# A change to a kernel

A Trainium2 kernel in raw Bass. Each change is traced through the code before it is run; then its result is given, and at the end why.

## The inputs

From the reference program:

~~~python
kernel_name = 'mk_gps_d2_gnn_r8_40cd40'
~~~

The reference program's inputs, by name, type and shape:

~~~text
x: float32 [1250, 512]
src: int32 [40000]
dst: int32 [40000]
edge_attr_8: float32 [40000, 8]
L0_gnn_Wq: float32 [512, 512]
L0_gnn_bq: float32 [512]
L0_gnn_Wk: float32 [512, 512]
L0_gnn_bk: float32 [512]
L0_gnn_Wv: float32 [512, 512]
L0_gnn_bv: float32 [512]
L0_gnn_Wo: float32 [512, 512]
L0_gnn_bo: float32 [512]
L0_gnn_ln_att_g: float32 [512]
L0_gnn_ln_att_b: float32 [512]
L0_gnn_ln_ff_g: float32 [512]
L0_gnn_ln_ff_b: float32 [512]
L0_gnn_W1: float32 [1024, 512]
L0_gnn_b1: float32 [1024]
L0_gnn_W2: float32 [512, 1024]
L0_gnn_b2: float32 [512]
L0_mix_Wq: float32 [512, 8, 64]
L0_mix_bq: float32 [8, 64]
L0_mix_Wk: float32 [512, 8, 64]
L0_mix_bk: float32 [8, 64]
L0_mix_Wv: float32 [512, 8, 64]
L0_mix_bv: float32 [8, 64]
L0_mix_Wo: float32 [8, 64, 512]
L0_mix_bo: float32 [512]
L0_mix_ln1_scale: float32 [512]
L0_mix_ln1_bias: float32 [512]
L0_mix_W1: float32 [512, 256]
L0_mix_b1: float32 [256]
L0_mix_W2: float32 [256, 512]
L0_mix_b2: float32 [512]
L0_mix_ln2_scale: float32 [512]
L0_mix_ln2_bias: float32 [512]
L0_ffn_ln_g: float32 [512]
L0_ffn_ln_b: float32 [512]
L0_ffn_Wq: float32 [512, 512]
L0_ffn_Wk: float32 [512, 512]
L0_ffn_Wv: float32 [512, 512]
L0_ffn_Wo: float32 [512, 512]
L0_ffn_qn_g: float32 [64]
L0_ffn_kn_g: float32 [64]
L0_ffn_gate_W: float32 [512, 8]
L0_ffn_gate_b: float32 [8]
L0_ffn_W1: float32 [8, 512, 256]
L0_ffn_b1: float32 [8, 256]
L0_ffn_W2: float32 [8, 256, 512]
L0_ffn_b2: float32 [8, 512]
L1_gnn_W_gcn: float32 [512, 512]
L1_gnn_b_gcn: float32 [512]
L1_gnn_W_dense: float32 [512, 512]
L1_gnn_b_dense: float32 [512]
L1_mix_w_qkv: float32 [1536, 512]
L1_mix_w_proj: float32 [512, 512]
L1_mix_b_proj: float32 [512]
L1_mix_w_q: float32 [8, 64]
L1_mix_w_k: float32 [8, 64]
L1_ffn_w_q: float32 [512, 512]
L1_ffn_keys: float32 [8, 256, 2, 32]
L1_ffn_weight_down_embed: float32 [8192, 512]
L1_ffn_weight_up_embed: float32 [8192, 512]
~~~

## The kernel

This version passes the check below. Parts that the changes do not touch are left out, as marked.

~~~python
from contextlib import ExitStack
import concourse.bass as bass
from concourse import mybir
ALU = mybir.AluOpType
ACT = mybir.ActivationFunctionType
AX_X = mybir.AxisListType.X
F32 = mybir.dt.float32
I32 = mybir.dt.int32
U32 = mybir.dt.uint32
BF16 = mybir.dt.bfloat16
F16 = mybir.dt.float16
KEY_HIGH = 2048.0
NODES = 1250
TP = 125
TILES = NODES // TP
C = 512
KC = C // 128
HEADS = 8
DH = C // HEADS
PAIRS = HEADS // 2
# ... lines 21 to 29 left out
UP = 4
ROW = HEADS + 1
# ... lines 32 to 36 left out
KEYS = 256
# ... lines 38 to 46 left out
SLOT = 5120
def gps_two_layers(nc, d):
    ctx = ExitStack()
    with ctx:
        def sem(name):
            return ctx.enter_context(nc.semaphore(name))
        TOP = 53200
        arena = ctx.enter_context(nc.sbuf_tensor("arena", [128, TOP], F32))
        banks = ctx.enter_context(nc.psum_tensor("banks", [128, 8 * BANK], F32))
        class Space:
            def __init__(self, at, end):
                self.at, self.end = at, end
            def take(self, n):
                self.at += n
                assert self.at <= self.end, (self.at, self.end)
                return arena[:, self.at - n:self.at]
        def bank(b, n=1):
            return banks[:, b * BANK:(b + n) * BANK]
# ... lines 65 to 68 left out
        def chunks(flat, n=TP, k=KC):
            return flat[:, 0:k * n].rearrange("p (k n) -> p k n", k=k)
        def tok(t, n=1):
            return slice(t * TP, (t + n) * TP)
        X = rows(arena[:, 0:SLOT])
        XN = rows(arena[:, SLOT:2 * SLOT])
        slot = [arena[:, (2 + i) * SLOT:(3 + i) * SLOT] for i in range(4)]
        BIG = 6 * SLOT
# ... lines 77 to 79 left out
        ones = const.take(128)
# ... lines 81 to 84 left out
        kept = const.take(32)
# ... lines 86 to 95 left out
        s_x = sem("x_loaded")
# ... lines 97 to 101 left out
        def link(dve, ins):
            steps["dve"] += 1
            ins.then_inc(s_dve, 1)
            dve.wait_ge(s_dve, steps["dve"])
# ... lines 106 to 163 left out
        def spread(eng, dst, src, s):
            eng.dma_start(dst[0:EVEN], src[0:EVEN]).then_inc(s, 16)
            eng.dma_start(dst[EVEN:TP], src[EVEN:TP]).then_inc(s, 16)
# ... lines 167 to 172 left out
        KEYS_AT = TOP - 4 * UP * EP
# ... lines 174 to 176 left out
        ATT_TURN = TILES + 1
# ... lines 178 to 217 left out
        s_row = sem("key_rows_copied")
# ... lines 219 to 239 left out
        def copy_bias(act, i, row):
            act.wait_ge(s_bias_in, i + 1)
            nc.scalar.activation(row[0:TP, :], bias_bank(i)[0:TP, :], ACT.Copy).then_inc(s_bias_out, 1)
        def const_pool(pool):
            nc.gpsimd.memset(zeros, 0.0).then_inc(s_const, 1)
            nc.gpsimd.memset(ident, 0.0)
            nc.gpsimd.memset(ones, 1.0).then_inc(s_table1, 1)
# ... lines 247 to 289 left out
        def table_zeroed(eng):
            eng.wait_ge(s_table0, ZEROED_FIRST)
            eng.wait_ge(s_table1, ZEROED_REST)
        def key_rows_act(act):
            act.wait_ge(s_keyT, 2)
            nc.scalar.activation(keysT[:, 0:4 * EP], bank(2), ACT.Copy)
            nc.scalar.activation(keysT[:, 4 * EP:KEY_BLOCKS * EP], bank(4)[:, 0:EP], ACT.Copy).then_inc(s_keyT, 1)
            act.wait_ge(s_wide, 1)
            nc.scalar.activation(keyrow[1][1][0:EP, (UP - 1) * EP:UP * EP], bank(5)[0:EP, 0:EP],
                                 ACT.Copy).then_inc(s_row, 1)
# ... lines 300 to 309 left out
        def spread_line(pe, h):
            if h >= 1:
                pe.wait_ge(s_row, h + 1)
            for i in range(UP):
                last = spread_key(line_bank(h)[:, EP * i:EP * (i + 1)], UP * h + 1 + i)
            last.then_inc(s_wide, 1)
        def copy_row(act, h):
            n, half = divmod(h, 2)
# ... lines 318 to 322 left out
            nc.scalar.activation(keyrow[n % 2][half][0:EP, :], line_bank(h)[0:EP, :], ACT.Copy).then_inc(s_row, 1)
# ... lines 324 to 367 left out
        def mark(dve, n):
            nexts = odd_next[0:UP - 1] + [odd_next[UP - 1 + n % 2]]
            dve.wait_ge(s_row, 2 * n + 2)
            def row(c, m):
                if c == 0:
                    return keyrow[(n + 1) % 2][1][0:EP, (UP - 1) * EP:UP * EP]
                half, at = divmod(c - 1, UP)
                return keyrow[n % 2][half][0:EP, at * EP:(at + m) * EP]
            for k in range(UP):
                c = TC * n + 2 * k
                if k == UP - 1:
                    dve.wait_ge(s_row, 2 * n + 3)
# ... lines 380 to 415 left out
        def sum_repeats(pe, n):
            nexts = odd_next[0:UP - 1] + [odd_next[UP - 1 + n % 2]]
            def part(c):
# ... lines 419 to 431 left out
        def weight_part(act, w, first):
# ... lines 433 to 435 left out
            nc.scalar.activation(by_part[0:EP, span, w], (vals, rest)[w > 0][0:EP, span], ACT.Copy).then_inc(s_part, 1)
# ... lines 437 to 485 left out
        def edges_pool(pool):
# ... lines 487 to 489 left out
            for c in range(USED):
# ... lines 491 to 494 left out
                if c >= 2:
                    pool.wait_ge(s_scat[c % 2], 16 * (c // 2))
# ... lines 497 to 503 stand in the diff
        def count_columns_dve(dve):
            link(dve, nc.vector.scalar_tensor_tensor(out=away[0:EP, 0:USED], in0=key[0:EP, 0:USED], scalar=SOON_KEY,
# ... lines 506 to 525 left out
        def table_filled(eng):
            eng.wait_ge(s_scat[0], 16 * -(-USED // 2))
            eng.wait_ge(s_scat[1], 16 * (USED // 2))
# ... lines 529 to 536 left out
        bq_m, bk_m, bv_m, bo_m, b2_m = (space.take(C) for _ in range(5))
# ... lines 538 to 552 left out
        m_ev = sem("mix_projection_read")
# ... lines 554 to 576 left out
        def mix_dve(dve):
# ... lines 578 to 583 left out
            dve.wait_ge(s_x, 32)
            ln_stats_dve(dve, X, 1e-5, between=between)
            for t in range(TILES):
                normalize(XN[0:TP, t, :], X[0:TP, t, :], t).then_inc(s_xn, 1)
            dve.wait_ge(s_bias_out, MIX_BIASES)
            for t in range(TILES):
                for j, (row, b) in enumerate(((q_m, bq_m), (k_m, bk_m), (v_m, bv_m))):
# ... lines 591 to 594 left out
                    nc.vector.tensor_tensor(row[0:TP, :], bank(2 + n % 2)[0:TP, :], b[0:TP, :],
                                            ALU.add).then_inc(m_ev, 1)
                dve.wait_ge(m_ev, 3 * t + 3)
# ... lines 598 to 672 left out
        def mix_act(act):
            for t in range(TILES + 1):
                if t < TILES:
# ... lines 676 to 678 left out
                    nc.scalar.activation(xT_m[t % 2], chunks(bank(0)[:, :], TP), ACT.Copy).then_inc(m_xT, 1)
# ... lines 680 to 685 left out
                if t >= 1:
                    act.wait_ge(m_tq, t)
                    nc.scalar.activation(qT_m[:, :, tok(t - 1)], chunks(bank(5)[:, :], TP), ACT.Copy).then_inc(m_qT, 1)
# ... lines 689 to 691 left out
            for t in range(TILES):
                act.wait_ge(m_ta, t + 1)
                if t >= 2:
                    act.wait_ge(m_wo, t - 1)
# ... lines 696 to 701 stand in the diff
                if t >= 2:
                    act.wait_ge(m_f1, t - 1)
                nc.scalar.activation(xT_m[t % 2], chunks(bank(t % 2)[:, :], TP), ACT.Copy).then_inc(m_hT, 1)
# ... lines 705 to 720 left out
        def mix_pe(pe):
# ... lines 722 to 737 left out
            for t in range(TILES):
# ... lines 739 to 744 left out
                for j, w in enumerate((wq_m, wk_m, wv_m)):
                    n = 3 * t + j
                    if n >= 2:
                        pe.wait_ge(m_ev, n - 1)
# ... lines 749 to 760 left out
            def num_den(t):
                if t >= 2:
                    pe.wait_ge(m_att, t - 1)
                for j in range(PAIRS):
# ... lines 765 to 768 left out
                for j in range(PAIRS):
                    last = nc.tensor.matmul(bank(2)[0:TP, 0:8], qT_m[:, j, tok(t)],
                                            ks_m[:, 8 * j:8 * j + 8], start=(j == 0), stop=(j == PAIRS - 1))
# ... lines 772 to 777 left out
            num_den(0)
# ... lines 779 to 787 stand in the diff
                pe.wait_ge(m_aT, t + 1)
                if t >= 2:
                    pe.wait_ge(m_h, t - 1)
# ... lines 791 to 796 stand in the diff
                if t >= 2:
# ... lines 798 to 813 left out
            for t in range(TILES):
                spread_line(pe, 2 * (FF_TURN + t))
                if t + 2 < TILES:
                    turn_h(t + 2)
                spread_line(pe, 2 * (FF_TURN + t) + 1)
# ... lines 819 to 824 left out
                if t >= 1:
# ... lines 826 to 831 stand in the diff
        space = Space(BUF, TOP)
# ... lines 833 to 837 left out
        kept_g = Space(space.at, TOP)
        part_max = kept_g.take(3 * TILES * HEADS)
        shift_g = kept_g.take(TILES * HEADS)
        shiftT = kept_g.take(NODES // 2).bitcast(BF16)
# ... lines 842 to 844 left out
        assert kept_g.at <= KEYS_AT
        wo_g = chunks(kept_g.take(KC * C), C)
        MARGIN = 40.0
        CH = [(0, 512), (512, 1024), (1024, NODES)]
        MAX_UNITS = [(t, j, a, b) for t in range(TILES) for j in range(PAIRS) for a, b in CH]
        g_s = sem("gnn_row_scores_ready")
        g_mx = sem("gnn_partial_maxima_ready")
        g_shift = sem("gnn_shift_step")
# ... lines 853 to 863 stand in the diff
        fold = Space(TOP - 2 * KC * C - KC * KEYS, TOP)
        right_w, down_w = chunks(fold.take(KC * C), C), chunks(fold.take(KC * KEYS), KEYS)
        left_w = chunks(fold.take(KC * C), C)
        wqd_out = left_w.rearrange("p k n -> p (k n)")[:, 0:KC * KEYS]
        aq_out = left_w.rearrange("p k n -> p (k n)")[:, KC * KEYS:KC * KEYS + KC * HEADS]
# ... lines 869 to 886 stand in the diff
                if t >= 1:
                    dve.wait_ge(z_turned, t)
                normalize(z_g[0:TP, :], XN[0:TP, t, :], t, kept_mean, kept_rstd).then_inc(z_rows, 1)
            def finish(t):
# ... lines 891 to 893 left out
                link(dve, nc.vector.tensor_tensor(X[0:TP, t, :], X[0:TP, t, :], h, ALU.add))
# ... lines 895 to 898 left out
            for t in range(TILES):
                if t + 1 < TILES:
                    finish(t + 1)
                for j, (row, b) in enumerate(((q_g[0:TP, :], bq_g), (k_g[0:TP, :], bk_g), (V_g[0:TP, t, :], bv_g))):
# ... lines 903 to 905 left out
                    nc.vector.tensor_tensor(row, bank(2 + j)[0:TP, :], b[0:TP, :], ALU.add).then_inc(g_ev, 1)
# ... lines 907 to 942 left out
        def gnn_act(act):
# ... lines 944 to 956 left out
            for t in range(TILES):
# ... lines 958 to 966 left out
                nc.scalar.activation(kT_g[:, :, tok(t)], chunks(bank(6)[:, :], TP), ACT.Copy).then_inc(g_qkT, 1)
# ... lines 968 to 977 left out
        def gnn_pe(pe):
            pe.wait_ge(s_wg, 16 * 3)
            def turn(t):
# ... lines 981 to 984 left out
            def after(t):
                pe.wait_ge(g_ev, 3 * t + 2)
# ... lines 987 to 995 left out
            for t in range(TILES):
                pe.wait_ge(z_cols, t + 1)
                for j, w in enumerate((wq_g, wk_g, wv_g)):
                    if t >= 1:
                        pe.wait_ge(g_ev, 3 * t - 2 + j)
# ... lines 1001 to 1015 left out
            pe.wait_ge(g_ev, 3 * TILES)
            pe.wait_ge(s_group, TURNS)
            pe.wait_ge(s_need, 3)
            for u, (t, j, a, b) in enumerate(MAX_UNITS):
                if u >= 4:
                    pe.wait_ge(g_mx, u - 3)
                for e in range(2):
                    last = nc.tensor.matmul(bank(2 * (u % 4) + e)[0:TP, 0:b - a],
                                            qT_g[64 * e:64 * e + 64, j, tok(t)], kT_g[64 * e:64 * e + 64, j, a:b],
# ... lines 1025 to 1030 left out
            last.then_inc(g_shift, 1)
            leave_stage(pe, "PE")
# ... lines 1033 to 1042 stand in the diff
        psum_g = [space.take(PAIRS * 2 * CHUNK).rearrange("p (j n) -> p j n", j=PAIRS) for _ in range(2)]
        w1_most, w1_last = arena[:, 30600:30600 + 3 * HID], space.take(HID)
        w1_g = [w1_most[:, k * HID:(k + 1) * HID] for k in range(3)] + [w1_last]
        space = Space(33792, SMALL)
        ring = [space.take(CHUNK * ROW).rearrange("p (n w) -> p n w", w=ROW) for _ in range(RING)]
# ... lines 1048 to 1054 stand in the diff
        P_g = [space.take(4 * CHUNK) for _ in range(PRING)]
        rden = space.take(CHUNK)
        s_tab = [sem(f"table_block_loaded_{i}") for i in range(RING)]
# ... lines 1058 to 1063 left out
        a_sum = sem("att_weights_summed")
        a_pv = sem("att_values_added")
        a_raw = sem("att_values_copied")
        a_den = sem("att_denominators_ready")
        a_r = sem("att_inverses_ready")
        a_bc = sem("att_inverses_spread")
        a_at = sem("att_values_divided")
        a_ca = sem("att_counts_gathered")
        a_ct = sem("att_counts_transposed")
# ... lines 1073 to 1143 stand in the diff
                t = 2 * c + u
                dve.wait_ge(a_wo, t + 1)
                nc.vector.tensor_tensor(XN[0:TP, t, :], bank(3)[0:TP, :], XN[0:TP, t, :], ALU.add).then_inc(a_x1, 1)
                if t >= 1:
# ... lines 1148 to 1164 stand in the diff
                dve.wait_ge(a_e, m + 1)
# ... lines 1166 to 1185 stand in the diff
                add(CHUNKS - 1, u)
# ... lines 1187 to 1213 stand in the diff
                nc.scalar.activation(plain_g[i % 2][0:TP, :], edge_block(i)[0:TP, :, HEADS], ACT.Copy,
                                     accum_out=degree_parts[0:TP, CHUNKS * b + c:CHUNKS * b + c + 1]).then_inc(a_ca, 1)
            def count_out(i):
                act.wait_ge(a_ct, i + 1)
                if i >= 2:
                    act.wait_ge(s_adj[i % 2], 32 * (i // 2))
                nc.scalar.activation(count_g[i % 2][0:TP, :, :],
# ... lines 1221 to 1247 stand in the diff
                for s in range(2):
                    for e in range(2):
                        nc.tensor.matmul(bank(at + e)[0:TP, CHUNK * s:CHUNK * (s + 1)],
                                         kT_g[64 * e:64 * e + 64, 2 * h + s, tok(b)],
                                         qT_g[64 * e:64 * e + 64, 2 * h + s, sources(c)],
                                         start=(s == 0), stop=False, skip_group_check=True)
                for s in range(2):
                    for e in range(2):
                        last = nc.tensor.matmul(bank(at + e)[0:TP, CHUNK * s:CHUNK * (s + 1)],
                                                pick[64 * e:64 * e + 64, 2 * (2 * h + s) + e, :],
                                                shiftT[64 * e:64 * e + 64, sources(c)],
# ... lines 1259 to 1267 stand in the diff
                        head = 2 * (2 * h + s) + e
                        last = nc.tensor.matmul(
# ... lines 1270 to 1276 stand in the diff
                if i >= 1:
                    pe.wait_ge(a_cc, i)
                for u in range(2):
# ... lines 1280 to 1299 stand in the diff
                    j = 2 * half + v
                    last = nc.tensor.matmul(bank(3)[:, CHUNK * v:CHUNK * (v + 1)], pick8[:, 128 * j:128 * (j + 1)],
                                            rden, start=True, stop=True)
                last.then_inc(a_bc, 1)
            def out(c, u):
                pe.wait_ge(a_at, 2 * c + 2)
                if u == 1:
                    pe.wait_ge(a_x1, 2 * c + 1)
# ... lines 1308 to 1336 stand in the diff
                unused_products(bank(4)[:, 0:C // 2], wo_g[:, 0, 0:C // 2], 1)
            for u in range(2):
                out(CHUNKS - 1, u)
                unused_products(bank(4)[:, 0:C // 2], wo_g[:, 0, 0:C // 2], 1)
            leave_stage(pe, "PE")
        space = Space(BUF, TOP)
# ... lines 1343 to 1356 left out
        def ff_dve(dve):
# ... lines 1358 to 1362 left out
                normalize(z_f[0:TP, :], XN[0:TP, t, :], t).then_inc(z_rows, 1)
            z(0)
# ... lines 1365 to 1370 stand in the diff
                    z(t + 3)
                dve.wait_ge(f_o, t + 1)
                nc.vector.tensor_tensor(X[0:TP, t, :], bank(6 + t % 2)[0:TP, :], X[0:TP, t, :],
                                        ALU.add).then_inc(f_x, 1)
                if t >= 1:
                    dve.wait_ge(f_x, t)
                    gather_stats(X, t - 1)
# ... lines 1378 to 1409 left out
        def ff_pe(pe):
            pe.wait_ge(s_wf, 16 * 7)
            def turn(t):
# ... lines 1413 to 1468 left out
        def fold_sp(sp):
            for w, n in ((left_w, "L1_mix_WqT"), (right_w, "L1_ffn_wqT"), (down_w, "L1_ffn_down")):
                sp.dma_start(w.rearrange("p k n -> p (k n)"), d[n]).then_inc(s_fw[1], 16)
            sp.dma_start(wq_col, d["L1_mix_w_q"]).then_inc(s_fw[1], 16)
            sp.wait_ge(f_step, 8)
            sp.dma_start(d["aq"], aq_out).then_inc(s_fold, 16)
            sp.dma_start(d["wqd"], wqd_out).then_inc(s_fold, 16)
        def fold_dve(dve):
            dve.wait_ge(s_fw[1], 16 * 4)
            link(dve, nc.vector.memset(wq_diag, 0.0))
            nc.vector.tensor_copy(wq_diag.rearrange("p k h -> p (k h)")[0:64, 0:KC * HEADS:10], wq_col[0:64, :])
            nc.vector.tensor_copy(wq_diag.rearrange("p k h -> p (k h)")[64:128, 1:KC * HEADS:10],
                                  wq_col[64:128, :]).then_inc(f_step, 1)
        def fold_part(dst, m, left, right):
            for k in range(KC):
# ... lines 1484 to 1508 stand in the diff
                fold_part(bank(5)[:, m * HEADS:(m + 1) * HEADS], m, left_w, wq_diag)
            for m in range(KC):
# ... lines 1511 to 1516 left out
            last.then_inc(f_step, 1)
        def fold_query_act(act):
            act.wait_ge(f_step, 7)
            nc.scalar.activation(aq_out, bank(5)[:, 0:KC * HEADS], ACT.Copy)
            nc.scalar.activation(wqd_out, banks[:, 6 * BANK:8 * BANK], ACT.Copy,
                                 scale=1.0 / (1.0 + 1e-5) ** 0.5).then_inc(f_step, 1)
        def ffn_dve(dve):
            ln_stats_dve(dve, X, 1e-5, gathered=True)
# ... lines 1525 to 1531 left out
            def z(t):
                if t >= 1:
                    dve.wait_ge(z_turned, Z_FFN + t)
                normalize(z_c[0:TP, :], X[0:TP, t, :], t, root=root).then_inc(z_rows, 1)
# ... lines 1536 to 1623 left out
        def ffn_pe(pe):
            def turn_qk(t):
                for which in range(2):
                    pe.wait_ge(c_n, 2 * t + which + 1)
                    if t == 0:
                        pe.wait_ge(f_step, 8)
# ... lines 1630 to 1632 left out
            def turn(t):
# ... lines 1634 to 1770 left out
        def causal_act(act):
            act.wait_ge(s_fold, 16 * 4)
# ... lines 1773 to 1781 left out
            def copies(p, i):
# ... lines 1783 to 1785 left out
                for e in range(2):
                    n = block_at(p) + 2 * i + e
                    act.wait_ge(b_tp, n + 1)
                    nc.scalar.activation(
                        pT_c[e][0:TP, b0:b1, :], bank(4 + e)[0:TP, 0:128 * (b1 - b0)]
                        .rearrange("p (b n) -> p b n", n=128)[:, :, 0:TP], ACT.Copy).then_inc(b_pt, 1)
            def values_out(t):
                act.wait_ge(b_pv, values_at(PAIRS * (t + 1)))
                nc.scalar.activation(aT_c, chunks(bank(6)[:, :], TP), ACT.Copy).then_inc(b_act, 1)
            def inverses(t):
                act.wait_ge(b_pe, 4 * t + TURNED)
                nc.scalar.activation(rT_c[0:HEADS, 0:TP], bank(7)[0:HEADS, 0:TP], ACT.Copy).then_inc(b_act, 1)
# ... lines 1798 to 1819 left out
        def causal_pe(pe):
# ... lines 1821 to 1831 left out
            def turn(p, i):
# ... lines 1833 to 1867 left out
            def out(t):
                pe.wait_ge(b_dve, 3 * t + SCALED)
                for m in range(KC):
                    for k in range(KC):
                        last = nc.tensor.matmul(bank(7)[:, m * TP:(m + 1) * TP], wo_f[:, k, m * 128:(m + 1) * 128],
                                                aT_c[:, k, :], start=(k == 0), stop=(k == KC - 1))
                last.then_inc(b_pe, 1)
# ... lines 1875 to 1912 left out
        EXPERT_END = BUF + 2 * KC * C + 1852
# ... lines 1914 to 2074 left out
        late = Space(EXPERT_END, TOP)
# ... lines 2076 to 2301 left out
        def l1_pe(pe):
# ... lines 2303 to 2314 left out
            for r in range(2):
# ... lines 2316 to 2318 left out
                for j, (a, b) in enumerate(CH):
                    for k in range(KC):
                        last = nc.tensor.matmul(bank(5 + j)[32 * k:32 * k + HEADS, 0:b - a], logit_w[r][:, k, :],
                                                xnT[:, k, a:b], start=True, stop=True, tile_position=(0, 32 * k),
                                                skip_group_check=True)
# ... lines 2324 to 2465 left out
        def last_dve(dve):
# ... lines 2467 to 2559 left out
            def sums(t):
# ... lines 2561 to 2563 left out
                inverse = nc.vector.reciprocal(rsum_p[t % 2][0:TP, :], rsum_p[t % 2][0:TP, :])
                if t < TILES - 1:
                    inverse.then_inc(p_dv, 1)
# ... lines 2567 to 2577 left out
            def add(t):
                dve.wait_ge(p_o, t + 1)
                nc.vector.tensor_tensor(X[0:TP, t, :], bank(3)[0:TP, :], X[0:TP, t, :], ALU.add).then_inc(p_dv, 1)
# ... lines 2581 to 2601 left out
            for half in range(2):
                dve.wait_ge(p_e, masks(TILES - 1) + half)
# ... lines 2604 to 2611 left out
        def last_act(act):
# ... lines 2613 to 2617 left out
            def copy_rows(t):
# ... lines 2619 to 2621 left out
                nc.scalar.activation(zT_p[t % 2], chunks(bank(0), TP), ACT.Copy).then_inc(p_zT, 1)
            def copy_queries(t):
# ... lines 2624 to 2626 left out
                nc.scalar.activation(qT_p[t % 2], chunks(bank(1), TP, 2), ACT.Copy, scale=bn_scale).then_inc(p_qT, 1)
# ... lines 2628 to 2630 left out
            def mark_largest(t):
                act.wait_ge(p_ps, compared(t))
                nc.scalar.activation(largest_p[t % 2][0:TP, :], largest_p[t % 2][0:TP, :], ACT.Relu,
                                     bias=ones[0:TP, 0:1]).then_inc(p_e, 1)
            def scale_tile(t):
# ... lines 2636 to 2638 left out
                nc.scalar.activation(y_p[0:TP, :], tile_bank(t), ACT.Copy, scale=dinv[0:TP, t:t + 1]).then_inc(p_ao, 1)
            def copy_out(t):
# ... lines 2641 to 2643 left out
                nc.scalar.activation(o_p[0:TP, :], bank(3)[0:TP, :], ACT.Copy).then_inc(p_ao, 1)
# ... lines 2645 to 2738 left out
            def out(t):
                pe.wait_ge(p_gw, t + 1)
                project(bank(3)[0:TP, :], chunks(gwT_p, TP, 2), up_p, k=2).then_inc(p_o, 1)
# ... lines 2742 to 2825 left out
            last_pe(pe)
# ... lines 2827 to 2832 stand in the diff
    d["l1_bias"] = nc.dram_tensor("l1_bias", (1, C), F32).ap()
def lay_out(a):
# ... lines 2835 to 2845 left out
    o = {"x": np.ascontiguousarray(a["x"].reshape(TILES, TP, C).transpose(1, 0, 2)).reshape(TP, TILES * C),
         "src": by_column(np.concatenate([a["src"], np.arange(PADS, dtype=a["src"].dtype)])),
         "dst": by_column(np.concatenate([a["dst"], np.full(PADS, NODES, a["dst"].dtype)])),
# ... lines 2849 to 2901 left out
~~~

## The check

Each version is built for the chip and then run in the instruction-level simulator with its race detector on. The run must end, and the outputs must be finite and agree with the reference within bounds. A version can fail by a data race, a semaphore race, a deadlock, NaN or inf, wrong values, a read of memory that it has not written, or a refusal by the build. The simulator fills memory that was never written with NaN and refuses most reads of bytes that still belong to an earlier tile.

## Change 1, to the kernel above

~~~diff
--- before.py
+++ after.py
@@ -497,7 +497,7 @@
                 pool.indirect_dma_start(
                     d["table"], bass.IndirectOffsetOnAxis(ap=cell[0:EP, c:c + 1].bitcast(U32), axis=0),
                     vals[0:EP, c * ROW:(c + 1) * ROW], None, compute_op=ALU.add).then_inc(s_scat[c % 2], 16)
-        SOON_TILES = 8
+        SOON_TILES = 5
         SOON_KEY = float(SOON_TILES * TP * NODES + 1)
         ALL_EVEN, ALL_ODD = 16 * -(-USED // 2), 16 * (USED // 2)
         needed_even, needed_odd = (pairs_needed[0:1, 2 + v:3 + v].bitcast(U32) for v in range(2))
@@ -696,6 +696,8 @@
                 nc.scalar.activation(xT_m[t % 2], chunks(bank(4)[:, :], TP), ACT.Copy).then_inc(m_aT, 1)
                 for half in range(2):
                     copy_row(act, 2 * (ATT_TURN + t) + half)
+                if 0 <= t - FOLD_FROM <= KC:
+                    fold_dense_act(act, t - FOLD_FROM)
             ln_stats_act(act)
             def hT(t):
                 act.wait_ge(m_th, t + 1)
@@ -779,9 +781,11 @@
             num_den(1)
             turn_row(0)
             for t in range(TILES):
-                spread_line(pe, 2 * (ATT_TURN + t))
                 if t + 2 < TILES:
                     num_den(t + 2)
+                if 0 <= t - FOLD_FROM - 1 <= KC:
+                    pe.wait_ge(f_step, t - FOLD_FROM)
+                spread_line(pe, 2 * (ATT_TURN + t))
                 spread_line(pe, 2 * (ATT_TURN + t) + 1)
                 if t + 1 < TILES:
                     turn_row(t + 1)
@@ -791,6 +795,9 @@
                 project(bank(5 + t % 2)[0:TP, :], xT_m[t % 2], wo_m).then_inc(m_wo, 1)
                 if t >= 1:
                     sum_repeats(pe, ATT_TURN + t - 1)
+                if 0 <= t - FOLD_FROM <= KC:
+                    pe.wait_ge(s_row, 2 * (ATT_TURN + t) + 3)
+                    fold_dense_pe(pe, t - FOLD_FROM)
             sum_repeats(pe, ATT_TURN + TILES - 1)
             def turn_h(t):
                 pe.wait_ge(m_h1, t + 1)
@@ -826,6 +833,7 @@
                     sum_repeats(pe, FF_TURN + t - 1)
             sum_repeats(pe, FF_TURN + TILES - 1)
             leave_stage(pe, "PE")
+        FOLD_FROM = 2
         wg = Space(BIG, 36864)
         wq_g, wk_g, wv_g = (chunks(wg.take(KC * C), C) for _ in range(3))
         qT_g, kT_g, V_g = cols(slot[0]), cols(slot[3]), rows(slot[2])
@@ -853,11 +861,9 @@
         g_pick = sem("gnn_selectors_ready")
         s_wg = sem("gnn_qkv_weights_loaded")
         s_bg = sem("gnn_qkv_biases_loaded")
-        fold = Space(3 * SLOT, 4 * SLOT)
-        dense_left, dense_right = (chunks(fold.take(KC * C), C) for _ in range(2))
-        both_bias, bg_col = fold.take(C), fold.take(KC)
-        fold = Space(BIG, 33792)
-        wgd_out, bias_out = chunks(fold.take(KC * C), C), fold.take(C)
+        fold = Space(BIG, 36864)
+        dense_left, dense_right, wgd_out = (chunks(fold.take(KC * C), C) for _ in range(3))
+        both_bias, bias_out, bg_col = bv_m, bk_m, bq_m[:, 0:KC]
         fold = Space(BUF + 4064, TOP)
         wq_col = fold.take(KC)
         wq_diag = fold.take(KC * HEADS).rearrange("p (k h) -> p k h", h=HEADS)
@@ -869,18 +875,30 @@
         s_fw = [sem(f"fold_weights_loaded_{v}") for v in range(2)]
         s_fold = sem("folded_weights_stored")
         f_step = sem("fold_step")
+        f_part = sem("dense_fold_part_ready")
         g_proj = sem("gnn_projected")
         g_ev = sem("gnn_projection_read")
         g_tqk = sem("gnn_qk_transposed")
         g_qkT = sem("gnn_qkT_copied")
         def gnn_w_sp(sp):
             table_zeroed(sp)
+            for w, n in ((dense_left, "L1_gnn_W_gcnT"), (dense_right, "L1_gnn_W_dense")):
+                sp.dma_start(w.rearrange("p k n -> p (k n)"), d[n]).then_inc(s_fw[0], 16)
+            sp.wait_ge(m_ev, 3 * TILES)
+            sp.dma_start(both_bias[0:2, :], d["L1_bias_rows"]).then_inc(s_fw[0], 16)
+            sp.dma_start(bg_col, d["L1_gnn_b_gcn"]).then_inc(s_fw[0], 16)
+            sp.wait_ge(f_step, KC + 1)
+            sp.dma_start(d["wgd"], wgd_out.rearrange("p k n -> p (k n)")).then_inc(s_fold, 16)
+            sp.dma_start(d["l1_bias"], bias_out[0:1, :]).then_inc(s_fold, 16)
+            sp.wait_ge(s_fold, 32)
             for w, n in ((wq_g, "Wq"), (wk_g, "Wk"), (wv_g, "Wv")):
                 sp.dma_start(w.rearrange("p k n -> p (k n)"), d["L0_gnn_" + n]).then_inc(s_wg, 16)
         def gnn_sp(sp):
             sp.wait_ge(s_stage, 3)
             for b, n in ((lg_g[:, 0:KC], "ln_att_g"), (lg_g[:, KC:2 * KC], "ln_att_b")):
                 load(sp, b, "L0_gnn_" + n, s_bg)
+            sp.wait_ge(g_ev, 3 * TILES)
+            spread(sp, d["x_kept"], X[0:TP, :, :].rearrange("p t c -> p (t c)"), s_x)
             sp.wait_ge(s_sum, TURNS)
         def gnn_dve(dve):
             def z(t):
@@ -1033,10 +1051,13 @@
         STEPS = TILES * HEADS
         CHUNK = 2 * TP
         CHUNKS = NODES // CHUNK
-        PER = 2 * TILES
-        UNITS = CHUNKS * PER
+        HALF = TILES // 2
+        PASSES = 2 * CHUNKS
+        PER = 2 * HALF
+        UNITS = PASSES * PER
         ADDS = PER - 2
-        BLOCKS = CHUNKS * TILES
+        BLOCKS = PASSES * HALF
+        assert SOON_TILES == HALF
         RING, PRING = 3, 3
         w2_g = chunks(slot[3], C, HID // 128)
         space = Space(3 * SLOT, 4 * SLOT)
@@ -1048,7 +1069,10 @@
         aside = arena[:, BIG:BIG + CHUNK * ROW].rearrange("p (n w) -> p n w", w=ROW)
         CLEAR = 160
         assert 33792 + 2 * CHUNK * ROW <= 36864 + CLEAR * ROW
-        DVE_SUMS = PER - 2
+        DVE_PASSES = 4
+        values_kept = arena[:, 0:CHUNKS * PAIRS * CHUNK].rearrange("p (c j n) -> p c j n", c=CHUNKS, j=PAIRS)
+        dens_kept = arena[:, KEYS_AT + 640:KEYS_AT + 640 + NODES]
+        X_EARLY = 4 * PAIRS * CHUNK // C
         count_g = [space.take(CHUNK).rearrange("p (u n) -> p u n", u=2) for _ in range(2)]
         space = Space(BUF, BUF + 4616)
         plain_g = [space.take(CHUNK) for _ in range(2)]
@@ -1073,71 +1097,79 @@
         a_cc = sem("att_counts_copied")
         a_wo = sem("att_out_projected")
         a_x1 = sem("att_added_to_x")
-        DEN, SPREAD, OUT = 1, (4, 6), (8, 11)
+        DEN, SPREAD, OUT = 1, (3, 5), (7, 9)
         def unit_scores(m):
             at = (4 + 2 * (m % 2)) * BANK
             return banks[0:TP, at:at + 2 * BANK].rearrange("p (e n) -> p e n", e=2)[:, :, 0:2 * CHUNK]
         def place(m):
-            c, r = divmod(m, PER)
-            b, h = divmod(r, 2)
-            return c, b, h
+            g, r = divmod(m, PER)
+            n, h = divmod(r, 2)
+            return g, n, h
+        def chunk_and_tile(i):
+            g, n = divmod(i, HALF)
+            late, c = divmod(g, CHUNKS)
+            return c, HALF * late + n
         def weights_of(m):
-            c, b, h = place(m)
-            if b == 0:
-                return psum_g[c % 2][0:TP, 2 * h:2 * h + 2, :].rearrange("p s n -> p (s n)")
-            return P_g[(m - 2 * (c + 1)) % PRING][0:TP, :]
+            g, n, h = place(m)
+            if n == 0:
+                return psum_g[g % 2][0:TP, 2 * h:2 * h + 2, :].rearrange("p s n -> p (s n)")
+            return P_g[(m - 2 * (g + 1)) % PRING][0:TP, :]
         def edge_block(i):
-            return aside if i < TILES and i % RING == RING - 1 else ring[i % RING]
+            return aside if i < BLOCKS // 2 and i % RING == RING - 1 else ring[i % RING]
         def sources(c):
             return slice(c * CHUNK, (c + 1) * CHUNK)
         def block_loaded(eng, i):
             eng.wait_ge(s_tab[i % RING], 32 * (i // RING + 1))
         def att_sp(sp):
             sp.dma_start(wo_g.rearrange("p k n -> p (k n)"), d["L0_gnn_Wo"]).then_inc(s_wo_g, 16)
-            for w, n in ((dense_left, "L1_gnn_W_gcnT"), (dense_right, "L1_gnn_W_dense")):
-                sp.dma_start(w.rearrange("p k n -> p (k n)"), d[n]).then_inc(s_fw[0], 16)
-            sp.dma_start(both_bias[0:2, :], d["L1_bias_rows"]).then_inc(s_fw[0], 16)
-            sp.dma_start(bg_col, d["L1_gnn_b_gcn"]).then_inc(s_fw[0], 16)
             sp.wait_ge(s_stage, 6)
             soon_filled(sp)
             table = d["table"][1:CELLS + 1, :].rearrange("(s n) w -> s n w", n=NODES)
             adj_v = d["adj"].rearrange("(c u p) n -> c p u n", u=2, p=TP)
             def load_block(i):
-                c, b = divmod(i, TILES)
-                if i == SOON_TILES:
+                c, b = chunk_and_tile(i)
+                if i == BLOCKS // 2:
                     table_filled(sp)
                 spread(sp, edge_block(i)[0:TP, :, :], table[tok(b), sources(c), :], s_tab[i % RING])
             for i in range(RING):
-                if i == RING - 1:
-                    sp.wait_ge(f_step, 5)
-                    sp.dma_start(d["wgd"], wgd_out.rearrange("p k n -> p (k n)")).then_inc(s_fold, 16)
-                    sp.dma_start(d["l1_bias"], bias_out[0:1, :]).then_inc(s_fold, 16)
-                    sp.wait_ge(s_fold, 32)
                 load_block(i)
             for i in range(BLOCKS):
-                c, b = divmod(i, TILES)
+                c, b = chunk_and_tile(i)
                 sp.wait_ge(a_cc, i + 1)
                 spread(sp, adj_v[c][:, :, tok(b)], count_g[i % 2][0:TP, :, :], s_adj[i % 2])
                 if i + RING < BLOCKS:
                     sp.wait_ge(a_p, 2 * (i + 1))
                     load_block(i + RING)
-                if i == 2 * TILES:
+                if i == 3 * TILES:
                     sp.dma_start(w1_most, d["L0_gnn_W1"][:, 0:3 * HID]).then_inc(s_wf, 16)
-                if i == 3 * TILES:
+                if i == 4 * TILES:
                     sp.dma_start(w1_last, d["L0_gnn_W1"][:, 3 * HID:4 * HID]).then_inc(s_wf, 16)
             sp.wait_ge(a_s, UNITS)
             sp.dma_start(w2_g.rearrange("p k n -> p (k n)"), d["L0_gnn_W2"]).then_inc(s_wf, 16)
+            flat_x = X[0:TP, :, :].rearrange("p t c -> p (t c)")
+            for v, (c, a, b) in enumerate(((CHUNKS - 1, 0, X_EARLY * C), (CHUNKS, X_EARLY * C, TILES * C))):
+                sp.wait_ge(a_at, 2 * c)
+                if v == 1:
+                    sp.wait_ge(s_x, 96)
+                spread(sp, flat_x[:, a:b], d["x_kept"][:, a:b], s_x)
             for v in range(2):
                 sp.wait_ge(s_adj[v], 32 * BLOCKS // 2)
         def att_dve(dve):
-            def inverse(c):
-                dve.wait_ge(a_den, c + 1)
-                link(dve, nc.vector.tensor_scalar(rden, bank(3)[:, 0:CHUNK], 1e-37, None, ALU.max))
+            def inverse(g):
+                dve.wait_ge(a_den, g + 1)
+                late, c = divmod(g, CHUNKS)
+                now, kept = bank(3)[:, 0:CHUNK], dens_kept[:, sources(c)]
+                if not late:
+                    nc.vector.tensor_copy(kept, now).then_inc(a_r, 1)
+                    return
+                link(dve, nc.vector.tensor_tensor(rden, now, kept, ALU.add))
+                link(dve, nc.vector.tensor_scalar(rden, rden, 1e-37, None, ALU.max))
                 nc.vector.reciprocal(rden, rden).then_inc(a_r, 1)
             def divide(c, half):
-                dve.wait_ge(a_raw, c + 1)
+                dve.wait_ge(a_raw, CHUNKS + c + 1)
+                part = qT_g[:, 2 * half:2 * half + 2, sources(c)]
+                link(dve, nc.vector.tensor_tensor(part, part, values_kept[:, c, 2 * half:2 * half + 2, :], ALU.add))
                 dve.wait_ge(a_bc, 2 * c + half + 1)
-                part = qT_g[:, 2 * half:2 * half + 2, sources(c)]
                 nc.vector.tensor_tensor(part, bank(3)[:, 0:2 * CHUNK].rearrange("p (j n) -> p j n", j=2), part,
                                         ALU.mult).then_inc(a_at, 1)
             def add(c, u):
@@ -1148,17 +1180,15 @@
                     dve.wait_ge(a_x1, t)
                     gather_stats(XN, t - 1)
             for m in range(UNITS):
-                c, b, h = place(m)
+                g, n, h = place(m)
                 r = m % PER
                 if h == 0:
-                    block_loaded(dve, c * TILES + b)
-                if b == 0:
-                    if m == 0:
-                        dve.wait_ge(f_step, 5)
-                    if c >= 2:
-                        dve.wait_ge(a_den, c - 1)
+                    block_loaded(dve, m // 2)
+                if n == 0:
+                    if g >= 2:
+                        dve.wait_ge(a_den, g - 1)
                 else:
-                    k = m - 2 * (c + 1)
+                    k = m - 2 * (g + 1)
                     if k >= PRING:
                         dve.wait_ge(a_sum, k - PRING + 1)
                         dve.wait_ge(a_pv, k - PRING + 2 * ((k - PRING) // ADDS + 1) + 1)
@@ -1166,20 +1196,23 @@
                 nc.vector.tensor_tensor(
                     weights_of(m).rearrange("p (s e n) -> p s e n", s=2, e=2),
                     unit_scores(m).rearrange("p e (s n) -> p s e n", s=2),
-                    edge_block(c * TILES + b)[0:TP, :, 4 * h:4 * h + 4].rearrange("p n (s e) -> p s e n", s=2),
+                    edge_block(m // 2)[0:TP, :, 4 * h:4 * h + 4].rearrange("p n (s e) -> p s e n", s=2),
                     ALU.mult).then_inc(a_p, 1)
-                if 2 <= m - 1 < 2 + DVE_SUMS:
+                if m >= 1 and place(m - 1)[1] and place(m - 1)[0] < DVE_PASSES:
                     sum_weights(nc.vector, dve, m - 1)
-                if c >= 1:
-                    if r == DEN + 2:
-                        inverse(c - 1)
-                    for half in range(2):
-                        if r == SPREAD[half] + 1:
-                            divide(c - 1, half)
-                    for u in range(2):
-                        if r == OUT[u] + 2:
-                            add(c - 1, u)
-            inverse(CHUNKS - 1)
+                if g > CHUNKS + 1 and r == 0:
+                    add(g - CHUNKS - 2, 1)
+                if g >= 1:
+                    if r == DEN + 1:
+                        inverse(g - 1)
+                    if g > CHUNKS:
+                        for half in range(2):
+                            if r == SPREAD[half] + 1:
+                                divide(g - CHUNKS - 1, half)
+                        if r == OUT[0] + 1:
+                            add(g - CHUNKS - 1, 0)
+            add(CHUNKS - 2, 1)
+            inverse(PASSES - 1)
             for half in range(2):
                 divide(CHUNKS - 1, half)
             for u in range(2):
@@ -1187,27 +1220,31 @@
             dve.wait_ge(a_x1, TILES)
             leave_stage(dve, "DVE")
         def sum_weights(ops, eng, m):
-            c, b, h = place(m)
+            g, n, h = place(m)
             eng.wait_ge(a_p, m + 1)
-            if b == 1:
+            if n == 1:
                 eng.wait_ge(a_pv, m - 1)
             else:
-                eng.wait_ge(a_sum, m - 2 * (c + 1) - 1)
-            total_p = psum_g[c % 2][0:TP, 2 * h:2 * h + 2, :].rearrange("p s n -> p (s n)")
+                eng.wait_ge(a_sum, m - 2 * (g + 1) - 1)
+            total_p = psum_g[g % 2][0:TP, 2 * h:2 * h + 2, :].rearrange("p s n -> p (s n)")
             ops.tensor_tensor(total_p, total_p, weights_of(m), ALU.add).then_inc(a_sum, 1)
         def att_pool(pool):
-            pool.wait_ge(a_sum, DVE_SUMS)
-            for m in range(2 + DVE_SUMS, UNITS):
+            pool.wait_ge(a_sum, ADDS * DVE_PASSES)
+            for m in range(PER * DVE_PASSES, UNITS):
                 if place(m)[1]:
                     sum_weights(nc.gpsimd, pool, m)
         def att_act(act):
-            def copied(c):
-                act.wait_ge(a_pv, PER * (c + 1))
-                nc.scalar.activation(qT_g[:, :, sources(c)].rearrange("p (b j) n -> p b j n", j=2),
+            def copied(g):
+                act.wait_ge(a_pv, PER * (g + 1))
+                late, c = divmod(g, CHUNKS)
+                if g == 0:
+                    act.wait_ge(s_x, 64)
+                out = qT_g[:, :, sources(c)] if late else values_kept[:, c, :, :]
+                nc.scalar.activation(out.rearrange("p (b j) n -> p b j n", j=2),
                                      banks[:, 0:2 * BANK].rearrange("p (b n) -> p b n", b=2)[:, :, 0:2 * CHUNK]
                                      .rearrange("p b (j n) -> p b j n", j=2), ACT.Copy).then_inc(a_raw, 1)
             def gather(i):
-                c, b = divmod(i, TILES)
+                c, b = chunk_and_tile(i)
                 block_loaded(act, i)
                 if i >= 2:
                     act.wait_ge(a_ct, i - 1)
@@ -1221,27 +1258,27 @@
                                      bank(2)[0:TP, 0:CHUNK].rearrange("p (u n) -> p u n", u=2),
                                      ACT.Copy).then_inc(a_cc, 1)
             for m in range(UNITS):
-                c, b, h = place(m)
-                i = c * TILES + b
+                g, n, h = place(m)
+                i = m // 2
                 if i >= 1 and h == 0:
                     gather(i)
                 if m == 1:
-                    fold_dense_act(act)
                     gather(0)
                 act.wait_ge(a_s, m + 1)
                 nc.scalar.activation(unit_scores(m), unit_scores(m), ACT.Exp).then_inc(a_e, 1)
                 if h == 0 and i >= 1:
                     count_out(i - 1)
-                if c >= 1 and m % PER == 1:
-                    copied(c - 1)
+                if g >= 1 and m % PER == 1:
+                    copied(g - 1)
             count_out(BLOCKS - 1)
-            copied(CHUNKS - 1)
+            copied(PASSES - 1)
             leave_stage(act, "ACT")
         def att_pe(pe):
             pe.wait_ge(s_wo_g, 16)
             pe.wait_ge(g_shift, 3)
             def scores(m):
-                c, b, h = place(m)
+                h = place(m)[2]
+                c, b = chunk_and_tile(m // 2)
                 at = 4 + 2 * (m % 2)
                 if m >= 2:
                     pe.wait_ge(a_p, m - 1)
@@ -1259,9 +1296,10 @@
                                                 start=False, stop=(s == 1), skip_group_check=True)
                 last.then_inc(a_s, 1)
             def values(m):
-                c, b, h = place(m)
-                if b == 0 and h == 0 and c >= 1:
-                    pe.wait_ge(a_raw, c)
+                g, n, h = place(m)
+                b = chunk_and_tile(m // 2)[1]
+                if n == 0 and h == 0 and g >= 1:
+                    pe.wait_ge(a_raw, g)
                 pe.wait_ge(a_p, m + 1)
                 for s in range(2):
                     for e in range(2):
@@ -1270,7 +1308,7 @@
                             bank(h)[64 * e:64 * e + 64, CHUNK * s:CHUNK * (s + 1)],
                             V_g[0:TP, b, DH * head:DH * (head + 1)],
                             weights_of(m)[:, CHUNK * (2 * s + e):CHUNK * (2 * s + e + 1)],
-                            start=(b == 0 and s == 0), stop=(b == TILES - 1 and s == 1), skip_group_check=True)
+                            start=(n == 0 and s == 0), stop=(n == HALF - 1 and s == 1), skip_group_check=True)
                 last.then_inc(a_pv, 1)
             def counts(i):
                 pe.wait_ge(a_ca, i + 1)
@@ -1280,20 +1318,22 @@
                     last = nc.tensor.transpose(bank(2)[0:TP, u * TP:(u + 1) * TP],
                                                plain_g[i % 2][0:TP, u * TP:(u + 1) * TP], ident[0:TP, 0:TP])
                 last.then_inc(a_ct, 1)
-            def denominators(c):
-                pe.wait_ge(a_sum, ADDS * (c + 1))
-                if c >= 1:
-                    pe.wait_ge(a_x1, 2 * c)
+            def denominators(turn):
+                pe.wait_ge(a_sum, ADDS * (turn + 1))
+                if 1 <= turn <= CHUNKS:
+                    pe.wait_ge(a_r, turn)
+                if turn > CHUNKS:
+                    pe.wait_ge(a_x1, 2 * (turn - CHUNKS))
                 for a in range(2):
                     for g in range(4):
                         j, e = divmod(4 * a + g, 2)
                         last = nc.tensor.matmul(bank(3)[32 * g:32 * g + 32, 0:CHUNK], eye32[0:TP, 32 * a:32 * a + 32],
-                                                psum_g[c % 2][0:TP, j, CHUNK * e:CHUNK * (e + 1)],
+                                                psum_g[turn % 2][0:TP, j, CHUNK * e:CHUNK * (e + 1)],
                                                 start=(a == 0), stop=(a == 1), tile_position=(0, 32 * g), skip_group_check=True)
                 last.then_inc(a_den, 1)
             def spread_inverses(c, half):
                 if half == 0:
-                    pe.wait_ge(a_r, c + 1)
+                    pe.wait_ge(a_r, CHUNKS + c + 1)
                 else:
                     pe.wait_ge(a_at, 2 * c + 1)
                 for v in range(2):
@@ -1308,29 +1348,27 @@
                 project(bank(3)[0:TP, :], qT_g[:, :, tok(2 * c + u)], wo_g).then_inc(a_wo, 1)
             scores(0)
             scores(1)
-            fold_dense_pe(pe)
-            pe.wait_ge(f_step, 5)
             for n in range(3):
                 nc.tensor.matmul(bank(3)[0:TP, :], ident[0:TP, 0:TP], V_g[0:TP, n, :], start=True, stop=True)
             for m in range(UNITS):
-                c, b, h = place(m)
+                g, n, h = place(m)
                 r = m % PER
                 if m + 2 < UNITS:
                     scores(m + 2)
                 values(m)
                 if h == 0:
-                    counts(c * TILES + b)
-                if c >= 1:
-                    if r == DEN:
-                        denominators(c - 1)
+                    counts(m // 2)
+                if g >= 1 and r == DEN:
+                    denominators(g - 1)
+                if g > CHUNKS:
                     for half in range(2):
                         if r == SPREAD[half]:
-                            spread_inverses(c - 1, half)
+                            spread_inverses(g - CHUNKS - 1, half)
                     for u in range(2):
                         if r == OUT[u]:
-                            out(c - 1, u)
+                            out(g - CHUNKS - 1, u)
             unused_products(bank(4), wo_g[:, 0, :], 2)
-            denominators(CHUNKS - 1)
+            denominators(PASSES - 1)
             unused_products(bank(4), wo_g[:, 0, :], 2)
             for half in range(2):
                 spread_inverses(CHUNKS - 1, half)
@@ -1365,6 +1403,10 @@
             z(1)
             z(2)
             for t in range(TILES):
+                if t == 0:
+                    dve.wait_ge(s_x, 96)
+                if t == X_EARLY:
+                    dve.wait_ge(s_x, 128)
                 link(dve, nc.vector.tensor_tensor(X[0:TP, t, :], X[0:TP, t, :], XN[0:TP, t, :], ALU.add))
                 link(dve, nc.vector.tensor_tensor(X[0:TP, t, :], X[0:TP, t, :], b2_g[0:TP, :], ALU.add))
                 if t + 3 < TILES:
@@ -1484,25 +1526,22 @@
                 last = nc.tensor.matmul(dst, left[:, k, m * 128:(m + 1) * 128], right[:, k, :],
                                         start=(k == 0), stop=(k == KC - 1))
             return last
-        def fold_dense_pe(pe):
-            pe.wait_ge(s_fw[0], 16 * 4)
-            for k in range(KC):
-                nc.tensor.matmul(bank(0)[0:1, :], bg_col[:, k:k + 1], dense_right[:, k, :], start=(k == 0), stop=False)
-            nc.tensor.matmul(bank(0)[0:1, :], ones[0:2, 0:1], both_bias[0:2, :], start=False, stop=True).then_inc(f_step, 1)
-            for m in range(1, KC):
-                if m == KC - 1:
-                    pe.wait_ge(f_step, 2)
-                last = fold_part(bank(m), m, dense_left, dense_right)
+        def fold_dense_pe(pe, part):
+            if part == 0:
+                pe.wait_ge(s_fw[0], 16 * 4)
+                for k in range(KC):
+                    nc.tensor.matmul(bank(3)[0:1, :], bg_col[:, k:k + 1], dense_right[:, k, :], start=(k == 0), stop=False)
+                last = nc.tensor.matmul(bank(3)[0:1, :], ones[0:2, 0:1], both_bias[0:2, :], start=False, stop=True)
+            else:
+                last = fold_part(bank(3), part - 1, dense_left, dense_right)
+            last.then_inc(f_part, 1)
+        def fold_dense_act(act, part):
+            act.wait_ge(f_part, part + 1)
+            if part == 0:
+                last = nc.scalar.activation(bias_out[0:1, :], bank(3)[0:1, :], ACT.Copy)
+            else:
+                last = nc.scalar.activation(wgd_out[:, part - 1, :], bank(3), ACT.Copy)
             last.then_inc(f_step, 1)
-            fold_part(bank(0), 0, dense_left, dense_right).then_inc(f_step, 1)
-        def fold_dense_act(act):
-            act.wait_ge(f_step, 1)
-            nc.scalar.activation(bias_out[0:1, :], bank(0)[0:1, :], ACT.Copy).then_inc(f_step, 1)
-            act.wait_ge(f_step, 3)
-            for m in range(1, KC):
-                nc.scalar.activation(wgd_out[:, m, :], bank(m), ACT.Copy)
-            act.wait_ge(f_step, 4)
-            nc.scalar.activation(wgd_out[:, 0, :], bank(0), ACT.Copy).then_inc(f_step, 1)
         def fold_query_pe(pe, between):
             pe.wait_ge(f_step, 6)
             for m in range(KC):
@@ -2827,6 +2866,7 @@
 def scratch(nc, d):
     d["table"] = nc.dram_tensor("edge_table", (TABLE_ROWS, ROW), F32).ap()
     d["adj"] = nc.dram_tensor("adjacency", (NODES, NODES), F32).ap()
+    d["x_kept"] = nc.dram_tensor("x_before_graph", (TP, TILES * C), F32).ap()
     d["wgd"] = nc.dram_tensor("gcn_dense_weights", (128, KC * C), F32).ap()
     d["aq"] = nc.dram_tensor("global_query_weights", (128, KC * HEADS), F32).ap()
     d["wqd"] = nc.dram_tensor("expert_down_weights", (128, KC * KEYS), F32).ap()
~~~

### Trace

1. Hunks in diff order.
- `SOON_TILES` goes from 8 to 5.
- mix_act and mix_pe gain one dense-fold part per tile for t=2..6, in bank 3, with `f_part`, `f_step` and `s_row`. `spread_line` moves behind `num_den`.
- The fold operands move to BIG..36864 and to bv_m, bk_m and bq_m.
- gnn_w_sp loads the fold, stores it, then loads Wq/Wk/Wv. gnn_sp stores X to `x_kept` (`s_x`).
- Attention becomes 10 passes of 5 tiles, with `values_kept` over X, `dens_kept`, new table, count and weight indices, and new DVE, Pool, ACT and PE schedules.
- X is reloaded, and ff_dve waits on `s_x`. The fold helpers are rewritten, and scratch gains `x_kept`.

2. Fold space. BIG = 30720 and 36864-30720 = 6144 = 3·2048, an exact fit. The later wq_g/wk_g/wv_g use the same range and load after `wait_ge(s_fold, 32)`. The stores follow `f_step` 5. The fifth ACT copy waited `f_part` 5, so PE has read dense_left and dense_right by then. No overwrite happens early.

3. Fold operands. both_bias = bv_m and bg_col = bq_m load after `m_ev` 30, the last DVE bias add. bias_out = bk_m is written after `f_part` 1, which follows `s_fw[0]` 64 and so `m_ev` 30. All four loads land before the first fold matmul. Operand shapes [2,512] and [128,4] match `both_bias[0:2]` and `bg_col[:, k:k+1]`.

4. Can bank 3 be shared with the key rows? `copy_row(h)` brings `s_row` to h+2. At tile t PE waits 2(ATT_TURN+t)+3, so both copies of that tile are out. Part t-2 is written and ACT copies it. At t=3 PE waits `f_step` 1 before spreading, and at t=7 it waits 5. The line_bank and sum_repeats bank lines are left out. The printed waits bracket the row copies on both sides.

5. Does the moved `num_den(t+2)` lock? It waits `m_att` t+1 and then t+2. ACT copies the rows of tile t only after `m_ta` t+1, whose turn PE issued in iteration t-1. DVE attention for t cannot need those rows without having been circular before. ACT at t waits `f_part` after its two row copies, exactly what PE's `s_row` wait needs. SP's loads depend on table_zeroed and `m_ev`, not on this loop. No cycle shows.

6. `f_step` total: five ACT copies, one each, give 5. fold_dve makes 6, and fold_query_pe waits 6. The waits for 5 removed from att_pe and att_dve guarded banks 0..3 and the old psum_g overlap, both gone with the fold.

7. X storage. finish() writes X through `link` before the last `g_ev`; SP waits `g_ev` 30 and stores, so `s_x` goes 32→64. ACT waits 64 before the first values_kept write, 5·4·250 = 5000 columns, under 5120. Reload 1 waits `a_at` 8: chunks 0..3 (columns 0..3999) are divided. X_EARLY = 4000//512 = 7, so it writes 0..3583. Reload 2 waits `a_at` 10 and `s_x` 96. ff_dve waits 96 at t=0 and 128 at t=7. Increments 97..128 cannot start before 96, so no threshold is met by mixed DMAs. Store completion reaches SP through ACT, `a_raw`, DVE and `a_at`. This fits the Trainium skill's DMA page, which asks for the completion semaphore before a dependent DMA.

8. dens_kept. With EP=128 (four EP blocks fill bank 2), KEYS_AT = 53200-2048 = 51152, so the buffer is 51792..53041, inside TOP. Key rows end with `s_sum` TURNS in gnn. Does wo_g reach it? Its start is set in left-out lines, so the overlap is not settled, and the verdict does not use it. left_w also covers 51152..53199, but its call place is left out and wo_g's own placement implies a later stage.

9. Table blocks. BLOCKS = 50. Blocks 0..24 use b=0..4, matching 5 soon tiles; i=25 waits table_filled. aside is used for i=2..23 and ring[2] first at i=26, after the fill. Rings 0 and 1 end at 33792+4500 = 38292, under 38304. Does soon_filled still clear those 160 columns with fewer soon tiles? The lines using CLEAR are left out; no printed line shows it failing. w1_most loads at i=30, after `a_cc` 31 and `a_p` 62, when aside is dead; kT_g ends at 30600.

10. Weights. PER=10, ADDS=8. At m=12, g=1 and k=8: slot 2. The `a_pv` formula for k-3=5 gives 5+2+1 = 8, unit 7, correct. psum_g at g=2 waits `a_den` 1. DVE sums m-1 for passes 0..3: 32 adds, unit 39 summed at m=40. Pool starts after 32, at m=40. Last m=99: n=4, k=79; the n>1 wait is `a_sum` 78, the same half's previous sum.

11. ACT and PE. values(10) waits `a_raw` 1. ACT reaches copied(0) after Exp(11), whose scores PE issued at m=9. At m=10 PE's scores(12) wait `a_p` 11, which needs only Exp(10). PE has values(0..9) behind it for `a_pv` 10, so the chain moves.

12. Bank 3. denominators 1..5 wait `a_r` 1..5, each after inverse() read the bank. denominators(6) at g=7, r=1 waits `a_x1` 2; DVE does add(0,1) at g=7, r=0. At g=6: PE spreads at r=3 and 5, DVE divides at r=4 and 6, PE projects at r=7 and 9, DVE adds at r=8 and at g=7, r=0. spread half 0 waits `a_r` 6, half 1 waits `a_at` 1, and out(0,1) waits `a_x1` 1. The tail: add(3,1) makes 8, which denominators(9) needs; then inverse(9), divide(4), add(4,0) and add(4,1).

13. Sums. copied(5+c) writes qT_g only after late pass c, the last reader of those queries. divide waits `a_raw` 6+c, adds through `link`, then scales by the inverse. rden adds both halves through `link`, one PSUM operand only. The start and stop flags follow n=0 and n=4. Counts of each (c,b) pair occur once, and s_adj ends at 32·25 each.

14. Weighing. No printed line gives a fault. The riskiest new access is the values_kept overlay of X, closed by `act.wait_ge(s_x, 64)` and the `a_at` waits before reload. The remaining risk is in the left-out CLEAR logic and the wo_g placement. The forecast is a pass.

Verdict before the run: it passes the check (chance of passing: 77 in 100).

### Result

The version passed the check.

## Why change 1 passed

A near version failed with a data race:

~~~text
RaceCondition: Single-core race (core 0)
WRITE(arena) without proper synchronization with prior op READ(arena) which is PE instruction #2685, but this WRITE is only synchronized with PE instructions through #2670.
Prior Instruction I-13727 :  PE Matmult wait:S[att_inverses_ready]>=3 out=[dt.float32@banks_set+1536:[[4096, 32], [1, 250]]] in=[dt.float32@arena_set+15360:[[53200, 125], [1, 250]], dt.float32@arena_set+49613:[[53200, 125], [1, 32]]] start_tensor_calc=True stop_tensor_calc=False tile_size=(128, 32) tile_position=(0, 0) 
[cut]
~~~

From that version to this one:

~~~diff
--- before.py
+++ after.py
@@ -1319,15 +1319,15 @@
                                                plain_g[i % 2][0:TP, u * TP:(u + 1) * TP], ident[0:TP, 0:TP])
                 last.then_inc(a_ct, 1)
-            def denominators(g):
-                pe.wait_ge(a_sum, ADDS * (g + 1))
-                if 1 <= g <= CHUNKS:
-                    pe.wait_ge(a_r, g)
-                if g > CHUNKS:
-                    pe.wait_ge(a_x1, 2 * (g - CHUNKS))
+            def denominators(turn):
+                pe.wait_ge(a_sum, ADDS * (turn + 1))
+                if 1 <= turn <= CHUNKS:
+                    pe.wait_ge(a_r, turn)
+                if turn > CHUNKS:
+                    pe.wait_ge(a_x1, 2 * (turn - CHUNKS))
                 for a in range(2):
                     for g in range(4):
                         j, e = divmod(4 * a + g, 2)
                         last = nc.tensor.matmul(bank(3)[32 * g:32 * g + 32, 0:CHUNK], eye32[0:TP, 32 * a:32 * a + 32],
-                                                psum_g[g % 2][0:TP, j, CHUNK * e:CHUNK * (e + 1)],
+                                                psum_g[turn % 2][0:TP, j, CHUNK * e:CHUNK * (e + 1)],
                                                 start=(a == 0), stop=(a == 1), tile_position=(0, 32 * g), skip_group_check=True)
                 last.then_inc(a_den, 1)
~~~

The fragile place is `denominators`. Its body has `for g in range(4)`, so a parameter named `g` is overwritten before the operand is formed. In the near version `psum_g[g % 2]` therefore picks by column group, not by pass. Here `turn` survives the loop, and `psum_g[turn % 2]` reads the sums of its own pass.

The message fits. `S[att_inverses_ready]>=3` marks turn 3. `arena_set+15360` is 3·5120, the start of `psum_g[0]`, and tile_position (0, 0) is inner g = 0. Turn 3 should read `psum_g[1]`, at 17360.

The writer is not named. It is likely Pool's `sum_weights(42)` into `psum_g[0]`: it waits `a_p` 43, `a_pv` 41 and `a_sum` 32, and none of these covers the read issued at m=41. In passes 1 to 3 DVE did the sums after `inverse(g - 1)` had waited `a_den`, so the same misread was ordered there.

With `turn`, `denominators(3)` reads `psum_g[1]`. Its next writers are the products of pass 5, after `dve.wait_ge(a_den, g - 1)` with value 4. Pool's sums follow those products through `a_p`. The rule comes from the code (Python name rebinding) and the message (a write must be ordered after the read).

On a chip. No chip run of this version is shown, and a pass in the simulator leaves that open.

The trace in hindsight. The forecast was right. Step 14 rested the pass on the overlay of X. Steps 10, 12 and 13 check `a_den`, bank 3 and the sums, but none tests which `psum_g` half `denominators` reads inside its inner loop, the place where the near version broke. Recounts hold: 3·5120 = 15360; k = 8 at m=12 with `a_pv` 8; 32 DVE sums; `s_x` 64, 96, 128. The doubts of steps 4, 8 and 9 (line_bank, wo_g's placement, CLEAR) rested on left-out lines; the passing run settles them for the simulator only.

To carry over. When a change indexes double buffers by pass inside a function with inner loops, check that no loop variable rebinds the index name. When some sums move to another engine, check that its waits still cover the last reader of each buffer.
